# A change to a kernel

A Trainium2 kernel in raw Bass. Each change is traced through the code before it is run; then its result is given, and at the end why.

## The inputs

The reference program's inputs, by name, type and shape:

~~~text
x: float32 [8, 256, 128]
ctx_1024: float32 [8, 256, 128]
mask_Bx1xSxS2_ik1: int32 [8, 1, 256, 256]
mask_1x1xSxS2_ik0: int32 [1, 1, 256, 256]
g_xattn: float32 [4]
g_ffn: float32 [4]
L0_xattn_Wq: float32 [128, 128]
L0_xattn_Wk: float32 [128, 128]
L0_xattn_Wv: float32 [128, 128]
L0_ffn_gate_wi: float32 [128, 512]
L0_ffn_gate_bi: float32 [512]
L0_ffn_gate_wo: float32 [512, 128]
L0_ffn_gate_bo: float32 [128]
L0_ffn_exp_wi: float32 [8, 128, 512]
L0_ffn_exp_bi: float32 [8, 512]
L0_ffn_exp_wo: float32 [8, 512, 128]
L0_ffn_exp_bo: float32 [8, 128]
L1_xattn_adj: float32 [256, 256]
L1_xattn_Wq: float32 [128, 128]
L1_xattn_bq: float32 [128]
L1_xattn_Wk: float32 [128, 128]
L1_xattn_bk: float32 [128]
L1_xattn_Wv: float32 [128, 128]
L1_xattn_bv: float32 [128]
L1_xattn_Wo: float32 [128, 128]
L1_xattn_bo: float32 [128]
L1_ffn_w1: float32 [512, 128]
L1_ffn_b1: float32 [512]
L1_ffn_w2: float32 [128, 512]
L1_ffn_b2: float32 [128]
L2_xattn_wq: float32 [128, 128]
L2_xattn_wk: float32 [128, 128]
L2_xattn_wv: float32 [128, 128]
L2_xattn_wo: float32 [128, 128]
L2_xattn_bo: float32 [128]
L2_ffn_Wg: float32 [8, 128]
L2_ffn_W1: float32 [8, 256, 128]
L2_ffn_b1: float32 [8, 256]
L2_ffn_A1: float32 [8, 16, 128]
L2_ffn_B1: float32 [8, 256, 16]
L2_ffn_W2: float32 [8, 128, 256]
L2_ffn_b2: float32 [8, 128]
L2_ffn_A2: float32 [8, 16, 256]
L2_ffn_B2: float32 [8, 128, 16]
L2_ffn_W3: float32 [8, 256, 128]
L2_ffn_b3: float32 [8, 256]
L2_ffn_A3: float32 [8, 16, 128]
L2_ffn_B3: float32 [8, 256, 16]
L3_xattn_wi: float32 [128, 64]
L3_xattn_Wo: float32 [1024, 128]
L3_xattn_bo: float32 [128]
L3_ffn_Wm: float32 [128, 128]
L3_ffn_bm: float32 [128]
L3_ffn_expert_emb: float32 [16, 16]
L3_ffn_W1: float32 [16, 16, 64]
L3_ffn_b1: float32 [16, 64]
L3_ffn_W2: float32 [16, 64, 16]
L3_ffn_b2: float32 [16, 16]
L3_ffn_Wo: float32 [128, 128]
L3_ffn_bo: float32 [128]
~~~

## The kernel

This version passes the check below. Parts that the changes do not touch are left out, as marked.

~~~python
import math
import concourse.bass as bass
from concourse import mybir
from contextlib import ExitStack
P = 128
BATCH, S, D = 8, 256, 128
NB = 2
TURNS = BATCH // NB
NT = NB * S // P
T = NT * P
H, DH = 16, 8
X_PARTS = (0, 0, 1, 1, 0, 2)
Y_PARTS = (0, 1, 0, 1, 2, 0)
NSEG = len(X_PARTS)
# ... lines 15 to 21 left out
E0, F0 = 8, 512
NC0 = F0 // P
N0 = NC0 * (E0 + 1)
RING = 3
# ... lines 26 to 29 left out
H3, E3, HD3, I3 = 8, 16, 16, 64
KS3 = NSEG * HD3
NEP = E3 * I3 // P
N3 = 2 * NEP
# ... lines 34 to 37 left out
NEG = -1.0e30
# ... lines 39 to 42 left out
    order = []
# ... lines 44 to 54 left out
    while any(t is not None for t in due):
# ... lines 56 to 76 left out
class Chain:
    def __init__(self, eng, sem):
        self.eng, self.sem, self.n = eng, sem, 0
    def __call__(self, ins):
        self.n += 1
        ins.then_inc(self.sem, 1)
        self.eng.wait_ge(self.sem, self.n)
# ... lines 84 to 88 left out
def flamingo(nc, A, out, turns=TURNS):
    f32, bf16, i32, u32 = mybir.dt.float32, mybir.dt.bfloat16, mybir.dt.int32, mybir.dt.uint32
    ALU, ACT, AX = mybir.AluOpType, mybir.ActivationFunctionType, mybir.AxisListType
    order = steps(turns)
    ctx = ExitStack()
    with ctx:
        def sb(name, shape, dt=f32):
            return ctx.enter_context(nc.sbuf_tensor(name, shape, dt))
        W = {}
# ... lines 98 to 100 left out
        ring = sb("l0_ring", [P, RING, 2, F0])
# ... lines 102 to 106 left out
        l0_exp_bo = sb("l0_exp_bo", [E0, P])
# ... lines 108 to 120 left out
        xT = [sb(f"xT{s}", [P, T]) for s in range(2)]
        cT = [sb(f"cT{s}", [P, T]) for s in range(2)]
# ... lines 123 to 127 left out
        m1 = sb("m1", [P, NT, S], i32)
        bfull = sb("bfull", [P, NT, S])
        b1q = sb("b1q", [P, 2, NT, S], bf16)
        qS = sb("qS", [P, NK, T], bf16)
        kS = sb("kS", [P, NK, T], bf16)
        kf = sb("kf", [P, T])
        qp = sb("qp", [P, 3, T], bf16)
        kp = sb("kp", [P, 3, T], bf16)
# ... lines 136 to 138 left out
        nmT = sb("nmT", [P, T], bf16)
        rc = sb("rc", [P, NT, H])
        att = sb("att", [P, NT, D])
        attT = sb("attT", [P, T])
        qf = attT
        pT = sb("pT", [P, NPB, 2 * T])
        oT = sb("oT", [P, 4, T])
# ... lines 146 to 153 left out
        hT = sb("hT", [P, 2, NC0, T])
        hid3 = hT[:].rearrange("p a c k -> p (a c) k")
        ex = sb("ex", [P, 4, T])
        rl = sb("rl", [P, 4, T])
# ... lines 158 to 172 left out
        qhT = kb[:, NT * F0:].rearrange("p (t c k) -> p t c k", t=NT, c=NC0)
        gates = sb("gates", [P, 32, E3])
        gb = gates[:].rearrange("p r e -> p (r e)").bitcast(bf16)
        qx = gb[:, 0:T].rearrange("p (t d) -> p t d", t=NT)
        qxT = gb[:, T:2 * T]
# ... lines 178 to 180 left out
        GT = rl[:, 3, :]
        part3 = rl[:, 0:2, :]
        sums3 = rl[:, 2:4, :]
        gate3 = sb("gate3", [P, 4, T])
        qp3 = gate3[:].rearrange("p n k -> p (n k)").bitcast(bf16)[:, 0:3 * T].rearrange("p (n k) -> p n k", n=3)
        qh3 = acc[:].rearrange("p t d -> p (t d)")
        rest3 = lg
        st3 = ex[:].rearrange("p j k -> p (j k)").bitcast(bf16).rearrange("p (h k) -> p h k", h=H3)
        gate_rows = nc.dram_tensor("f3_gate_rows", [P, T], f32).ap()
        homes = {"hT": hT[:].rearrange("p a c k -> p (a c k)"), "qP": qS[:].rearrange("p j k -> p (j k)").bitcast(f32),
                 "kP": kS[:].rearrange("p j k -> p (j k)").bitcast(f32), "rl": rl[:].rearrange("p a k -> p (a k)"),
                 "m1": m1[:].rearrange("p t k -> p (t k)").bitcast(f32), "ex": ex[:].rearrange("p a k -> p (a k)"),
                 "y": lg, "vfree": bfull[:].rearrange("p t k -> p (t k)"), "pT": pT[:].rearrange("p n k -> p (n k)"),
# ... lines 194 to 200 left out
        wo_sum = homes["oT"][:, F0:F0 + (E0 + 1) * P].rearrange("p (e d) -> p e d", d=P)
# ... lines 202 to 205 left out
        def sem(name):
            if name not in sems:
                sems[name] = ctx.enter_context(nc.semaphore(name))
            return sems[name]
# ... lines 210 to 222 left out
        def before(job, kind):
            jobs = [pair[kind] for pair in order if pair[kind] is not None]
            n = jobs.index(job)
            return jobs[n - 1] if n else None
        def attention_over(eng, job):
            last = before(job, 0)
            if last is not None:
                eng.wait_ge(*of("x_done", last[0], 8, 2 * last[1] + 1))
        def experts_over(eng, job):
# ... lines 232 to 237 stand in the diff
            eng.wait_ge(set_up, 5)
        block = ctx.enter_context(nc.Block())
        @block.gpsimd
        def _(pool):
            step = Chain(pool, sem("pool_step"))
            step(pool.memset(mhalf[:], -0.5))
            for row in (32, 96):
                step(pool.memset(kS[row:row + 32, :, :], 1.0))
            step(pool.memset(vA[:], 0.0))
            step(pool.memset(vA[:, :, :, DH:DH + 1], 1.0))
            pool.wait_ge(sem("setup_loaded"), 16 * len(SETUP_WEIGHTS))
            wo = [W["l0_wo"][:, e, :] for e in range(E0)] + [W["l0_wo8"]]
            for e in range(E0 + 1):
                part = [wo[e][:, fc * P:(fc + 1) * P] for fc in range(NC0)]
                step(pool.tensor_tensor(wo_sum[:, e, :], part[0], part[1], ALU.add))
                for fc in range(2, NC0):
                    step(pool.tensor_tensor(wo_sum[:, e, :], wo_sum[:, e, :], part[fc], ALU.add))
            pool.engine_nop().then_inc(sem("wo_sum"), 1)
            for dst, src in ((l2_bias_q, W["mask0_q"]), (l2_bias_k, W["mask0_k"])):
                step(pool.tensor_scalar(dst[:], src, 0.0, NEG, ALU.is_equal, ALU.mult))
            end_setup(pool)
            roots = [0, 0]
            def root(i):
                s = i % 2
# ... lines 262 to 282 stand in the diff
                step(pool.tensor_tensor(kf[:], kf[:], kp[:, 0, :], ALU.subtract))
                step(pool.tensor_copy(kp[:, 1, :], kf[:]))
                pool.tensor_tensor(kp[:, 2, :], kf[:], kp[:, 1, :], ALU.subtract).then_inc(sem("kp"), 1)
            def attention(i, a):
                yield 1.0
                if a == 3:
                    root(i)
                else:
                    attention_over(pool, (i, a))
# ... lines 292 to 302 stand in the diff
                    root(i)
# ... lines 304 to 314 stand in the diff
                            pool.tensor_tensor(sums3[:, a, :], sums3[:, a, :], part3[:, done % 2, :], ALU.add)\
                                .then_inc(sem("f3_acc"), 1)
                            done += 1
            for at, ff in order:
                play(attention(*at) if at else None, experts(*ff) if ff else None)
        @block.tensor
        def _(pe):
            pe.wait_ge(sem("setup_loaded"), 16 * len(SETUP_WEIGHTS))
            for m, (a, b) in enumerate((("l2_a1", "l2_b1"), ("l2_a3", "l2_b3"))):
# ... lines 324 to 338 left out
            for e in range(E0):
                last = pe.matmul(ps[0:E0, 5, 0:P], W["pick"][:, e, :], wo_sum[:, e + 1, :],
                                 start=e == 0, stop=e == E0 - 1)
# ... lines 342 to 350 left out
            def start_attention(i, a):
                attention_over(pe, (i, a))
# ... lines 353 to 361 left out
            def attention(i, a):
# ... lines 363 to 375 left out
                def scores_for_max(sl, n):
                    b, j = divmod(n, NK)
                    bias = {0: [], 1: [b1q[:, 0, 2 * b:2 * b + 2, :], b1q[:, 1, 2 * b:2 * b + 2, :]],
                            2: [l2_bias_q[:]]}[a]
                    for g in range(HP):
                        for k, part in enumerate(bias):
                            pe.matmul(bank(sl + g), ident_b[:], part.rearrange("p t k -> p (t k)"), start=k == 0,
                                      stop=False, skip_group_check=True)
                    for qt in range(2):
                        for g in range(HP):
                            row, at = 64 * g, b * S + qt * P
                            last = pe.matmul(bank(sl + g)[:, qt * S:(qt + 1) * S],
                                             qS[row:row + KS, j, at:at + P],
                                             kS[row:row + KS, j, b * S:(b + 1) * S],
                                             start=not bias, stop=True, skip_group_check=bool(bias))
# ... lines 391 to 397 left out
                def scores_for_exp(sl, v):
                    b, j = divmod(v, NK)
                    if j == 0:
                        pe.wait_ge(sem(f"shift_{b}"), 16 * HP * (m + 1))
                    bias = [l2_bias_k[:]] if a == 2 else []
                    for g in range(HP):
                        for part in bias:
                            pe.matmul(bank(sl + g), ident_b[:], part.rearrange("p t k -> p (t k)"), start=True,
                                      stop=False, skip_group_check=True)
                    for kt in range(2):
                        for g in range(HP):
                            row, at = 64 * g, b * S + kt * P
                            last = pe.matmul(bank(sl + g)[:, kt * S:(kt + 1) * S],
                                             kS[row:row + KX, j, at:at + P],
                                             qS[row:row + KX, j, b * S:(b + 1) * S],
                                             start=not bias, stop=True, skip_group_check=bool(bias))
                    last.then_inc(sem("s2"), 1)
                def values(w):
                    b, jj = divmod(w, NK // 2)
# ... lines 417 to 440 left out
                for name in ("k_stack", "q_stack"):
                    pe.wait_ge(sem(name), 16 * HP * NSEG * (m + 1))
                pe.wait_ge(*upto("vf", m, 1))
                if a == 1:
                    pe.wait_ge(sem("b1q_ready"), i + 1)
# ... lines 446 to 462 left out
                if a:
                    yield END + 3.0
                    pe.wait_ge(*upto("att_part", m, NB))
# ... lines 466 to 523 left out
            def selu_experts(i):
                s, g = i % 2, N0 * i
                def quarter(q):
                    e, t = divmod(q, NT)
                    if t == 0:
                        pe.wait_ge(sem("f0_h"), g + NC0 * (e + 1))
# ... lines 530 to 535 left out
                    last.then_inc(sem("f0_out"), 1)
# ... lines 537 to 539 left out
                for n in range(N0 + 5):
                    yield SLOT_0 * n
                    if n < N0:
                        e, fc = divmod(n, NC0)
                        k = (E0 + 1) * i + e
                        if fc == 0:
                            pe.wait_ge(sem(f"l0_in_{k % RING}"), 16 * (k // RING + 1))
# ... lines 547 to 550 left out
                    if n >= 6:
                        e, part = divmod(n - 6, NC0)
# ... lines 553 to 557 left out
                pe.wait_ge(sem("f0_act"), g + N0)
# ... lines 559 to 649 left out
            def head_experts(i):
# ... lines 651 to 661 left out
                def first(n):
                    k, h = divmod(n, 4)
                    a, ep = divmod(k, NEP)
                    if n == 0:
                        pe.wait_ge(sem("f3_stack"), 16 * NSEG * (i + 1))
                    if n >= 2:
                        pe.wait_ge(sem("f3_mid"), g + n - 1)
                    pe.matmul(bank(5 + n % 2), w1s[:, ep * P:(ep + 1) * P], st3[0:KS3, 4 * a + h, :],
                              start=True, stop=True).then_inc(sem("f3_in"), 1)
                def second(k):
                    pe.wait_ge(sem("f3_mid"), g + 4 * k + 4)
                    if k:
                        pe.wait_ge(sem("f3_prod"), N3 * i + k)
                    else:
                        pe.wait_ge(sem("f3_gT"), i + 1)
# ... lines 677 to 688 left out
                for k in range(N3):
                    yield 30.0 + 3.0 * k
                    second(k)
                    for n in range(4 * (k + 2), min(4 * (k + 3), 4 * N3)):
                        yield 30.5 + 3.0 * k + 0.6 * (n % 4)
                        first(n)
                yield 33.0 + 3.0 * N3
                pe.wait_ge(sem("f3_acc"), (N3 - 2) * (i + 1))
# ... lines 697 to 706 left out
        def _(act):
# ... lines 708 to 717 left out
            def attention(i, a):
# ... lines 719 to 724 left out
                if a == 1:
                    ins = act.activation(kf[:], bank(0), ACT.Identity, bias=W["l1_bk"][:])
# ... lines 727 to 738 left out
                if a == 1:
                    ins = act.activation(qf[:], bank(3), ACT.Identity, bias=q_bias[:], scale=SC)
# ... lines 741 to 748 left out
                for k, (kind, v) in enumerate(slots):
# ... lines 750 to 774 left out
            def class_attention(i):
# ... lines 776 to 783 left out
                yield 17.0
                act.wait_ge(sem("l3_max"), i + 1)
                for t in range(NT):
                    act.activation(ex3[:, t, :], bank(t // 2)[:, (t % 2) * S:(t % 2 + 1) * S], ACT.Exp,
                                   bias=colsa[:, 0, t:t + 1], accum_out=colsa[:, 1, t:t + 1])\
                       .then_inc(sem("l3_exp"), 1)
                yield 26.0
                act.wait_ge(sem("l3_pT_ps"), 2 * i + 1)
                act.activation(pT[:, 1, 0:T], bank(2), ACT.Copy).then_inc(sem("l3_pT_act"), 1)
                yield END + 14.0
# ... lines 794 to 807 stand in the diff
            def bit_layer(i):
                yield 7.0
                act.wait_ge(sem("f1_qxT_ps"), i + 1)
                act.activation(qxT, bank(7).bitcast(bf16)[:, 0:T], ACT.Copy).then_inc(sem("f1_qxT"), 1)
                yield 12.0
                for t in range(NT):
                    act.wait_ge(sem("f1_y"), NT * i + t + 1)
                    act.activation(hh[:, t, :], hT[:, 0, t, :], ACT.Gelu).then_inc(sem("f1_gelu"), 1)
                    act.wait_ge(sem("f1_gelu"), NT * i + t + 1)
                    act.activation(hT[:, 1, t, :], hh[:, t, :], ACT.Square, accum_out=cols[:, 0, t:t + 1])\
# ... lines 818 to 823 left out
            def silu_experts(i):
# ... lines 825 to 828 left out
                for n in range(N2):
# ... lines 830 to 833 left out
                    act.activation(ex[:, n % 2, :], bank(5), ACT.Silu,
                                   bias=W["l2_bias1"][:, n:n + 1]).then_inc(sem("f2_silu"), 1)
# ... lines 836 to 838 left out
            def head_experts(i):
                g = 4 * N3 * i
                yield 1.0
                act.wait_ge(sem("f3_h_ps"), i + 1)
                act.activation(qh3, bank(5), ACT.Identity, bias=W["l3_bm"][:]).then_inc(sem("f3_h"), 1)
# ... lines 844 to 846 left out
                for n in range(4 * N3):
                    yield (15.4 + 0.8 * n) if n < 8 else 31.0 + 3.0 * (n // 4 - 2) + 0.6 * (n % 4)
                    act.wait_ge(sem("f3_in"), g + n + 1)
                    if n >= 8:
                        act.wait_ge(sem("f3_out"), N3 * i + n // 4 - 1)
                    ep = (n // 4) % NEP
                    act.activation(hid3[:, n % 8, :], bank(5 + n % 2), ACT.Gelu, bias=W["l3_b1"][:, ep:ep + 1])\
# ... lines 854 to 859 left out
        def _(dve):
            step = Chain(dve, sem("dve_step"))
            dve.wait_ge(sem("setup_loaded"), 16 * len(SETUP_WEIGHTS))
            for n, name in enumerate(("l1_w1", "l1_w2")):
                step(dve.tensor_reduce(wsum[:, n:n + 1], W[name], AX.X, ALU.add, apply_absolute_value=True))
            dve.engine_nop().then_inc(sem("wsum_ready"), 1)
            dve.tensor_scalar(l0_exp_bias[:], W["l0_bi"][:], math.log(ALPHA), None, ALU.add)
            dve.tensor_scalar(q_bias[:], W["l1_bq"][:], SC, None, ALU.mult)
            w = W["l3_w1"]
            step(dve.tensor_copy(w1s[:], w))
            step(dve.scalar_tensor_tensor(w, w1s[:], W["less"][0:KS3, 0:1], w, ALU.mult, ALU.add))
            step(dve.tensor_copy(w1s[:], w))
            step(dve.scalar_tensor_tensor(w, w1s[:], W["less"][0:KS3, 1:2], w, ALU.mult, ALU.add))
            dve.tensor_copy(w1s[:], w)
            dve.tensor_reduce(wo3[:], W["l3_wo"].rearrange("p n d -> p d n"), AX.X, ALU.add)
            for m, name in enumerate(("l2_w1", "l2_w3")):
                dve.wait_ge(sem("lora"), m + 1)
                w = W[name][:].rearrange("p e h -> p (e h)")
                dve.tensor_tensor(w, w, ps[:, 4 * m:4 * m + 4, :].rearrange("p n k -> p (n k)"), ALU.add)\
# ... lines 879 to 881 left out
            dve.tensor_tensor(w, w, ps[:, 0:4, :].rearrange("p n k -> p (n k)"), ALU.add)
            dve.wait_ge(sem("colsum"), 1)
            dve.scalar_tensor_tensor(l0_gate_bo[:], bank(4, P), -LAMBDA * ALPHA, W["l0_gbo"], ALU.mult, ALU.add)
            dve.scalar_tensor_tensor(l0_exp_bo[:], ps[0:E0, 5, 0:P], -LAMBDA * ALPHA, W["l0_ebo"],
                                     ALU.mult, ALU.add)
            dve.wait_ge(sem("wabs"), 1)
            step(dve.tensor_scalar(wmean[:], bank(6, 2), 1.0 / (D * F0), 1e-5, ALU.mult, ALU.max))
            step(dve.reciprocal(wscale[:], wmean[:]))
            for n, (name, dst) in enumerate((("l1_w1", w1q), ("l1_w2", w2q))):
                step(dve.tensor_scalar(W[name], W[name], wscale[:, n:n + 1], -1.0, ALU.mult, ALU.max))
                step(dve.tensor_scalar(W[name], W[name], 1.0, MAGIC, ALU.min, ALU.add))
                step(dve.tensor_scalar(dst[:], W[name], -MAGIC, None, ALU.add))
            dve.wait_ge(sem("tg_ready"), 1)
            dve.tensor_scalar(tgl[:], tg[:, 4:5], LAMBDA, None, ALU.mult)
# ... lines 896 to 901 left out
            def statistics(i, src):
# ... lines 903 to 909 left out
                dve.tensor_scalar(vare[s][:], mv[s][:, :, 1], EPS, None, ALU.add).then_inc(sem(f"var_ready_{s}"), 1)
            def normal(i, src):
                s = i % 2
                root(i)
                for t in range(NT):
                    ins = dve.tensor_scalar(xn[s][:, t, :], src[:, t, :], mv[s][:, t, 0:1], rstd[s][:, t:t + 1],
                                            ALU.subtract, ALU.mult)
                ins.then_inc(sem(f"xn_ready_{s}"), 1)
            def add_to_x(i, n, src, gate):
                s = i % 2
                dve.scalar_tensor_tensor(x[s][:], src, gate, x[s][:], ALU.mult, ALU.add)\
                   .then_inc(sem(f"x_done_{s}"), 1)
                dve.wait_ge(*of("x_done", i, 8, n))
            def add_projected(i, n, banks_, bias, gate, to):
                to = to.rearrange("p (t d) -> p t d", t=NT)
                step(dve.tensor_tensor(to, banks_.rearrange("p (t d) -> p t d", t=NT),
                                       bias[:].unsqueeze(1).to_broadcast([P, NT, D]), ALU.add))
                add_to_x(i, n, to, tg[:, gate:gate + 1])
            def attention(i, a):
# ... lines 929 to 955 left out
                dve.tensor_tensor(qp[:, 2, :], rest_a, qp[:, 1, :], ALU.subtract).then_inc(sem("qp"), 1)
                def maxima(sl, n):
# ... lines 958 to 962 left out
                    if j == NK - 1:
# ... lines 964 to 966 left out
                        dve.scalar_tensor_tensor(parts[:, :, :, 1, :], row, CAP, parts[:, :, :, 0, :], ALU.min,
                                                 ALU.subtract).then_inc(sem("max_parts"), 1)
                def add_bias(sl, v):
# ... lines 970 to 973 left out
                    dve.tensor_tensor(both, both, full, ALU.add).then_inc(sem("biased"), 1)
# ... lines 975 to 988 left out
                for k, (kind, n) in enumerate(slots):
# ... lines 990 to 993 left out
                    if kind == "exp":
                        if a == 1:
                            if n == 0:
                                dve.wait_ge(sem("bfull_ready"), i + 1)
# ... lines 998 to 1005 left out
                if a == 0:
                    dve.wait_ge(*upto("att_part", m, NB))
# ... lines 1008 to 1016 left out
            def class_attention(i):
# ... lines 1018 to 1040 left out
                dve.tensor_copy(pT[:, 1, T:2 * T], bank(3)).then_inc(sem("l3_pT_dve"), 1)
# ... lines 1042 to 1066 left out
            def expert_weights(done, i):
# ... lines 1068 to 1071 left out
                dve.tensor_tensor(gw[:], oh[:, 0], oh[:, 1], ALU.add).then_inc(sem(done), 1)
# ... lines 1073 to 1098 left out
            def selu_experts(i):
                s, g = i % 2, N0 * i
                lgv = lg.rearrange("p (t d) -> p t d", t=NT)
                def gate():
                    dve.wait_ge(sem("f0_out"), g + NT)
                    dve.scalar_tensor_tensor(lgv, bank(7).rearrange("p (t d) -> p t d", t=NT), LAMBDA,
                                             l0_gate_bo[:].unsqueeze(1).to_broadcast([P, NT, D]),
                                             ALU.mult, ALU.add).then_inc(sem("f0_out_read"), NT)
# ... lines 1107 to 1115 left out
                for n in range(N0 + 6):
                    yield SLOT_0 * n + 1.6
                    e, part = divmod(n - 9, NC0)
                    if part == 0 and e == 0:
                        gate()
                    if part == 0 and e >= 1:
                        dve.wait_ge(sem("f0_out"), g + NT * (e + 1))
# ... lines 1123 to 1126 left out
                    if n < N0:
                        e, fc = divmod(n, NC0)
                        dve.wait_ge(sem("f0_act"), g + n + 1)
                        if fc == 0 and e >= 2:
                            dve.wait_ge(sem("f0_out"), g + NT * (e - 1))
                        dve.scalar_tensor_tensor(hT[:, e % 2, fc, :], ex[:, n % 4, :], ALPHA, rl[:, n % 4, :],
                                                 ALU.min, ALU.add).then_inc(sem("f0_h"), 1)
                yield SLOT_0 * (N0 + 8)
                dve.wait_ge(sem("f0_out_read"), g + N0)
# ... lines 1136 to 1138 left out
            def bit_layer(i):
# ... lines 1140 to 1146 left out
                for t in range(NT):
                    yield 10.0 + t
                    dve.wait_ge(sem("f1_h_ps"), NT * i + t + 1)
                    dve.scalar_tensor_tensor(hT[:, 0, t, :], bank(5 + t % 2), cols[:, 6, t:t + 1], W["l1_b1"][:],
                                             ALU.mult, ALU.add).then_inc(sem("f1_y"), 1)
# ... lines 1152 to 1158 left out
                for t in range(NT):
                    ins = dve.scalar_tensor_tensor(y[:, t, :], bank(7)[:, t * P:(t + 1) * P], cols[:, 6, t:t + 1],
                                                   W["l1_b2"][:], ALU.mult, ALU.add)
                step(ins)
                add_to_x(i, 4, y[:], tg[:, 5:6])
            def silu_experts(i):
# ... lines 1165 to 1171 left out
                dve.tensor_tensor(tws[:], mx8[:, 0:NT, 1], mx8[:, 0:NT, 0], ALU.subtract)\
# ... lines 1173 to 1175 left out
                step(dve.tensor_scalar(tws[:], tw[:, :, 1], 1.0, None, ALU.add))
                step(dve.reciprocal(tw[:, :, 0], tws[:]))
                step(dve.tensor_tensor(tw[:, :, 1], tw[:, :, 1], tw[:, :, 0], ALU.mult))
                chosen()
                expert_weights("f2_gate", i)
                for n in range(N2 + 3):
                    yield SLOT_2 * n + 2.0
                    if n < N2:
                        e, hc = divmod(n, NH2)
# ... lines 1185 to 1188 left out
                        dve.scalar_tensor_tensor(hT[:, e % 2, hc, :], bank(6), W["l2_bias3"][:, n:n + 1],
                                                 ex[:, n % 2, :], ALU.add, ALU.mult).then_inc(sem("f2_g"), 1)
# ... lines 1191 to 1200 left out
                step(dve.scalar_tensor_tensor(x[s][:], acc[:], tg[:, 6:7], x[s][:], ALU.mult, ALU.add))
# ... lines 1202 to 1204 left out
            def head_experts(i):
                yield 2.0
                dve.wait_ge(sem("f3_h"), i + 1)
                step(dve.tensor_copy(qp3[:, 0, :], qh3))
                step(dve.tensor_tensor(rest3, qh3, qp3[:, 0, :], ALU.subtract))
                step(dve.tensor_copy(qp3[:, 1, :], rest3))
                step(dve.tensor_tensor(qp3[:, 2, :], rest3, qp3[:, 1, :], ALU.subtract))
                dve.engine_nop().then_inc(sem("f3_parts"), 1)
# ... lines 1213 to 1219 left out
                dve.tensor_tensor(rl[:, 0, :].rearrange("p (r e) -> p r e", e=E3), lgv,
                                  mx8[:, :, 0:1].to_broadcast([P, 32, E3]), ALU.subtract)\
# ... lines 1222 to 1228 left out
                for k in range(2):
                    ins = dve.tensor_tensor(oh16[:, k], W["iota"][:].unsqueeze(1).to_broadcast([P, 32, E3]),
                                            ixf[:, :, k:k + 1].to_broadcast([P, 32, E3]), ALU.is_equal)
                step(ins)
                step(dve.tensor_tensor(oh16[:, 0], oh16[:, 0], oh16[:, 1], ALU.add))
                dve.wait_ge(sem("f3_exp"), i + 1)
                step(dve.tensor_reduce(gsum[:], gates[:], AX.X, ALU.add))
                step(dve.reciprocal(gsum[:], gsum[:]))
                step(dve.tensor_tensor(gates[:], gates[:], oh16[:, 0], ALU.mult))
                raw = gates[:].rearrange("p (n g) (q e) -> p n g q e", g=4, e=2)
                scale = gsum[:].rearrange("p (n g) -> p n g", g=4).unsqueeze(3).to_broadcast([P, 8, 4, NEP])
                for e in range(2):
                    dve.tensor_tensor(gates3[:, :, :, :, e], raw[:, :, :, :, e], scale, ALU.mult)\
# ... lines 1242 to 1244 left out
                dve.tensor_copy(GT, bank(7)).then_inc(sem("f3_gT"), 1)
                done = 0
                for k in range(N3):
                    yield 30.8 + 3.0 * k
                    a, ep = divmod(k, NEP)
                    n = N3 * i + k
                    dve.wait_ge(sem("f3_out"), n + 1)
                    dve.wait_ge(sem(f"f3_gate_in_{k % 4}"), 16 * (n // 4 + 1))
                    if ep and done >= 2:
                        dve.wait_ge(sem("f3_acc"), (N3 - 2) * i + done - 1)
                    to = part3[:, done % 2, :] if ep else sums3[:, a, :]
                    dve.scalar_tensor_tensor(to, bank(7), W["l3_b2"][:, ep:ep + 1], gate3[:, k % 4, :],
                                             ALU.add, ALU.mult).then_inc(sem("f3_prod"), 1)
                    done += ep > 0
                yield 35.0 + 3.0 * N3
                dve.wait_ge(sem("f3_o_ps"), i + 1)
                add_projected(i, 8, bank(5), W["l3_fbo"], 7, lg)
            layers = (selu_experts, bit_layer, silu_experts, head_experts)
            for at, ff in order:
                play((attention(*at) if at[1] < 3 else class_attention(at[0])) if at else None,
                     layers[ff[1]](ff[0]) if ff else None)
        @block.sync
        def _(sp):
            for name in SETUP_WEIGHTS:
                sp.dma_start(W[name] if name in SETUP_ONLY else W[name][:], A[name]).then_inc(sem("setup_loaded"), 16)
            rest = [name for name in WEIGHTS if name not in SETUP_WEIGHTS and name != "l0_wio"]
# ... lines 1271 to 1285 stand in the diff
                sp.dma_start(cr[:], cv[:, i * NT:(i + 1) * NT, :]).then_inc(sem("ctx_loaded"), 16)
            context_in(0)
# ... lines 1288 to 1294 stand in the diff
            sp.wait_ge(sem("weights_loaded"), 16 * len(rest))
            sp.sem_inc(set_up, 1)
            sp.wait_ge(set_up, 5)
# ... lines 1298 to 1306 stand in the diff
                    sp.wait_ge(*upto("s2", m - 1, 2 * NK))
                for n, part in enumerate(Y_PARTS):
                    for g in range(HP):
                        row = 64 * g + DH * n
                        sp.dma_start(kS[row:row + DH, :, :], kp[64 * g:64 * g + 64, part, :])\
                          .then_inc(sem("k_stack"), 16)
                yield 10.0
                sp.wait_ge(*upto("qp", m, 1))
                for n, part in enumerate(X_PARTS):
                    for g in range(HP):
# ... lines 1317 to 1327 stand in the diff
                        yield times[k] + 1.0
                        sp.wait_ge(*upto("nmT", m, b + 1))
                        for g in range(HP):
                            row = 64 * g + KS
                            sp.dma_start(qS[row:row + 2, :, b * S:(b + 1) * S],
                                         nmT[2 * NK * g:2 * NK * (g + 1), b * S:(b + 1) * S])\
                              .then_inc(sem(f"shift_{b}"), 16)
                if a == 0 and i + 1 < turns:
# ... lines 1336 to 1366 stand in the diff
                    sp.wait_ge(sem(f"stored_{i % 2}"), 16 * (i // 2 + 1))
                    sp.sem_inc(sem(f"x_free_{i % 2}"), 1)
            for at, ff in order:
                play(attention(*at) if at and at[1] < 3 else None, experts(*ff) if ff else None)
SLOT_0, SLOT_2 = 2.2, 4.2
WEIGHTS = {
    "ident": ([P, P], "f"), "ones": ([P, P], "f"), "pick": ([P, E0, E0], "f"), "iota": ([P, E3], "f"),
    "g": ([P, 8], "f"),
    "l0_wq": ([P, P], "f"), "l0_wk": ([P, P], "f"), "l0_wv": ([P, P], "f"),
# ... lines 1376 to 1379 left out
    "adj_q": ([P, 2, S], "f"), "adj_k": ([P, 2, S], "f"), "mask0_q": ([P, 2, S], "i"), "mask0_k": ([P, 2, S], "i"),
    "l0_wio": ([E0 + 1, P, 2 * F0], "f"), "l0_bi": ([P, (E0 + 1) * NC0], "f"),
    "l0_wo": ([P, E0, F0], "f"), "l0_wo8": ([P, F0], "f"),
    "l0_gbo": ([P, P], "f"), "l0_ebo": ([E0, P], "f"),
# ... lines 1384 to 1395 left out
SETUP_ONLY = {
    "l1_w1": ("m1", 0), "l1_w2": ("m1", F0), "l2_a1": ("hT", 0), "l2_b1": ("hT", E2 * P),
# ... lines 1398 to 1404 left out
def layout(I):
# ... lines 1406 to 1411 left out
    o = {"ident": np.eye(P, dtype=f), "ones": np.ones((P, P), f),
         "pick": np.repeat(np.eye(E0, dtype=f)[None], P, 0), "iota": rows(np.arange(E3, dtype=f))}
# ... lines 1414 to 1416 left out
    for a, (q, k, v) in enumerate((("Wq", "Wk", "Wv"), ("Wq", "Wk", "Wv"), ("wq", "wk", "wv"))):
        for name, w in (("q", q), ("k", k), ("v", v)):
            o[f"l{a}_w{name}"] = I[f"L{a}_xattn_{w}"].T if name == "v" else by_row(I[f"L{a}_xattn_{w}"]).T
    o["l1_wo"], o["l2_wo"] = I["L1_xattn_Wo"].T, I["L2_xattn_wo"].T
    o["l1_bq"], o["l1_bk"] = by_row(I["L1_xattn_bq"]), by_row(I["L1_xattn_bk"])
    o["l1_bv"], o["l1_bo"], o["l2_bo"] = rows(I["L1_xattn_bv"]), rows(I["L1_xattn_bo"]), rows(I["L2_xattn_bo"])
    o["adj_q"], o["adj_k"] = tiles(I["L1_xattn_adj"]), tiles(I["L1_xattn_adj"].T)
    m0 = I["mask_1x1xSxS2_ik0"][0, 0]
    o["mask0_q"], o["mask0_k"] = tiles(m0), tiles(m0.T)
    m1 = I["mask_Bx1xSxS2_ik1"][:, 0]
    o["mask1_q"] = m1.reshape(BATCH * S, S)
    o["mask1_k"] = m1.transpose(0, 2, 1).reshape(BATCH * S, S)
# ... lines 1429 to 1431 left out
    o["l0_bi"] = bi.reshape(-1, P).T
    by_part = wo.reshape(E0 + 1, NC0, P, P).transpose(0, 2, 1, 3).reshape(E0 + 1, P, F0)
    o["l0_wio"] = np.concatenate([wi, by_part], 2)
    o["l0_wo"], o["l0_wo8"] = by_part[0:E0].transpose(1, 0, 2), by_part[E0]
    o["l0_gbo"], o["l0_ebo"] = rows(I["L0_ffn_gate_bo"]), I["L0_ffn_exp_bo"]
    o["l1_w1"], o["l1_b1"] = I["L1_ffn_w1"].T, rows(I["L1_ffn_b1"])
    o["l1_w2"] = I["L1_ffn_w2"].T.reshape(NC0, P, P).transpose(1, 0, 2).reshape(P, F0)
    o["l1_b2"] = rows(I["L1_ffn_b2"])
    o["l2_wg"] = I["L2_ffn_Wg"].T
    for n in "13":
# ... lines 1442 to 1444 left out
        o[f"l2_bias{n}"] = I["L2_ffn_b" + n].reshape(-1, P).T
# ... lines 1446 to 1452 left out
    o["l3_wm"] = I["L3_ffn_Wm"].reshape(P, H3, HD3).transpose(0, 2, 1).reshape(P, P)
    o["l3_bm"] = I["L3_ffn_bm"].reshape(H3, HD3).T.reshape(P, 1)
    emb = np.zeros((HD3, H3, H3, E3), f)
# ... lines 1456 to 1458 left out
    o["l3_w1"] = np.tile(I["L3_ffn_W1"].transpose(1, 0, 2).reshape(HD3, E3 * I3), (NSEG, 1))
    less = np.zeros((P, 2), f)
    for n, part in enumerate(Y_PARTS):
        less[HD3 * n:HD3 * (n + 1), 0:part] = -1.0
    o["less"] = less
    o["l3_b1"] = I["L3_ffn_b1"].reshape(NEP, P).T
    w2 = np.zeros((2, I3, NEP, 2, HD3), f)
# ... lines 1466 to 1468 left out
    b2 = np.broadcast_to(I["L3_ffn_b2"].reshape(NEP, 2, HD3)[None], (4, NEP, 2, HD3))
    o["l3_b2"] = b2.transpose(0, 2, 3, 1).reshape(P, NEP)
    fo = np.broadcast_to(I["L3_ffn_Wo"].reshape(2, 4, 1, HD3, P), (2, 4, 2, HD3, P))
# ... lines 1472 to 1474 left out
def kernel(**inputs):
# ... lines 1476 to 1480 left out
    A = {k: nc.dram_tensor("in_" + k, v.shape, mybir.dt.from_np(v.dtype), kind="ExternalInput").ap()
         for k, v in arrays.items()}
    out = nc.dram_tensor("out_x", (BATCH * S, D), mybir.dt.float32, kind="ExternalOutput").ap()
    flamingo(nc, A, out)
    r = run(nc, [{"in_" + k: v for k, v in arrays.items()}], core_ids=[0])
    return r.results[0]["out_x"].reshape(BATCH, S, D)
~~~

## The check

Each version is built for the chip and then run in the instruction-level simulator with its race detector on. The run must end, and the outputs must be finite and agree with the reference within bounds. A version can fail by a data race, a semaphore race, a deadlock, NaN or inf, wrong values, a read of memory that it has not written, or a refusal by the build. The simulator fills memory that was never written with NaN and refuses most reads of bytes that still belong to an earlier tile. The race detector takes semaphore waits and drains, with what follows from them, as order. Queue order serves between TensorE's matmuls and transposes, except in the row-tile case below; on another engine it does not order a compute instruction's write after an earlier compute instruction's read, whatever the distance. It also counts as data races, when nothing orders them, two engines on one PSUM bank and 32-partition quadrant, reads included; two matmuls from different row tiles of one tiling mode into one bank and quadrant; and two Pool instructions in which different Q7 cores both read or both write the same 16 partitions, the cores being counted from each operand's start partition. A wait on an engine's compute instruction covers its earlier compute instructions. Most reads of SBUF or PSUM bytes last written under another tensor's name are refused, padding included.

## Change 1, to the kernel above

~~~diff
--- before.py
+++ after.py
@@ -232,6 +232,9 @@
             last = before(job, 1)
             if last is not None:
                 eng.wait_ge(*of("x_done", last[0], 8, 2 * last[1] + 2))
+        def expert_in(eng, k):
+            eng.dma_start(ring[:, k % RING], A["l0_wio"][k % (E0 + 1)].rearrange("p (a b) -> p a b", a=2))\
+               .then_inc(sem(f"l0_in_{k % RING}"), 16)
         set_up = sem("set_up")
         def end_setup(eng):
             eng.drain().then_inc(set_up, 1)
@@ -262,21 +265,23 @@
                 roots[s] += 1
                 pool.wait_ge(sem(f"var_ready_{s}"), roots[s])
                 pool.tensor_tensor(rstd[s][:], vare[s][:], mhalf[:], ALU.pow).then_inc(sem(f"rstd_ready_{s}"), 1)
-            def biases(i):
-                for side, adj in ((0, W["adj_q"]), (1, W["adj_k"])):
-                    pool.wait_ge(sem("masks_loaded"), 16 * (2 * i + side + 1))
-                    pool.tensor_scalar(bfull[:], m1[:], 0.0, NEG, ALU.is_equal, ALU.mult)\
-                        .then_inc(sem("mask_read"), 1)
-                    pool.wait_ge(sem("mask_read"), 2 * i + side + 1)
-                    for b in range(NB):
-                        step(pool.tensor_tensor(bfull[:, 2 * b:2 * b + 2, :], bfull[:, 2 * b:2 * b + 2, :],
-                                                adj[:], ALU.add))
-                    if side == 0:
-                        step(pool.tensor_copy(b1q[:, 0], bfull[:]))
-                        step(pool.tensor_tensor(bfull[:], bfull[:], b1q[:, 0], ALU.subtract))
-                        step(pool.tensor_copy(b1q[:, 1], bfull[:]))
-                        pool.engine_nop().then_inc(sem("b1q_ready"), 1)
-                pool.engine_nop().then_inc(sem("bfull_ready"), 1)
+            mq = A["mask1_q"].rearrange("(n p) k -> p n k", p=P)
+            mk = A["mask1_k"].rearrange("(n p) k -> p n k", p=P)
+            def mask_in(i, side):
+                pool.dma_start(m1[:], (mq, mk)[side][:, i * NT:(i + 1) * NT, :]).then_inc(sem("masks_loaded"), 16)
+            def bias(i, side):
+                pool.wait_ge(sem("masks_loaded"), 16 * (2 * i + side + 1))
+                step(pool.tensor_scalar(bfull[:], m1[:], 0.0, NEG, ALU.is_equal, ALU.mult))
+                for b in range(NB):
+                    step(pool.tensor_tensor(bfull[:, 2 * b:2 * b + 2, :], bfull[:, 2 * b:2 * b + 2, :],
+                                            (W["adj_q"], W["adj_k"])[side][:], ALU.add))
+                if side:
+                    pool.engine_nop().then_inc(sem("bfull_ready"), 1)
+            def query_bias(i):
+                step(pool.tensor_copy(b1q[:, 0], bfull[:]))
+                step(pool.tensor_tensor(bfull[:], bfull[:], b1q[:, 0], ALU.subtract))
+                step(pool.tensor_copy(b1q[:, 1], bfull[:]))
+                pool.engine_nop().then_inc(sem("b1q_ready"), 1)
             def keys(m):
                 pool.wait_ge(*upto("kf", m, 1))
                 step(pool.tensor_copy(kp[:, 0, :], kf[:]))
@@ -292,11 +297,33 @@
                     root(i)
                     yield 3.0
                     keys(place(i, a))
-                    if a == 1:
-                        yield 6.0
-                        biases(i)
+                    if i % 2 and a == 0:
+                        yield 10.0
+                        mask_in(i - 1, 0)
+                        yield 14.0
+                        bias(i - 1, 0)
+                        mask_in(i - 1, 1)
+                        yield 24.0
+                        query_bias(i - 1)
+                        yield 32.0
+                        bias(i - 1, 1)
+                    if a == 1 and i % 2 == 0:
+                        yield 10.0
+                        mask_in(i + 1, 0)
+                    if a == 1 and i % 2:
+                        yield 5.0
+                        bias(i, 0)
+                        mask_in(i, 1)
+                        yield 12.0
+                        query_bias(i)
+                        yield 22.0
+                        bias(i, 1)
                 yield END + 8.0
                 root(i)
+            spread_rows = gate_rows.rearrange("(k r) t -> k r t", r=8)
+            def gate_in(i, k):
+                pool.dma_start(gate3[:, k % 4, :], spread_rows[k].unsqueeze(1).to_broadcast([8, HD3, T]))\
+                    .then_inc(sem(f"f3_gate_in_{k % 4}"), 16)
             def experts(i, n):
                 yield 0.0
                 if n == 1:
@@ -304,11 +331,26 @@
                     yield 16.0
                     root(i)
                 if n == 3:
+                    yield 5.0
+                    pool.wait_ge(sem("f3_parts"), i + 1)
+                    for k, part in enumerate(X_PARTS):
+                        pool.dma_start(st3[HD3 * k:HD3 * (k + 1), :, :], qp3[:, part, :])\
+                            .then_inc(sem("f3_stack"), 16)
+                    yield 26.0
+                    pool.wait_ge(sem("f3_stack"), 16 * NSEG * (i + 1))
+                    pool.wait_ge(sem("f3_gT"), i + 1)
+                    pool.dma_start(gate_rows, GT).then_inc(sem("f3_rows_out"), 16)
+                    pool.wait_ge(sem("f3_rows_out"), 16 * (i + 1))
                     done = 0
+                    for k in range(4):
+                        gate_in(i, k)
                     for k in range(N3):
+                        yield 31.0 + 3.0 * k
                         a, ep = divmod(k, NEP)
+                        if k + 4 < N3:
+                            pool.wait_ge(sem("f3_prod"), N3 * i + k + 1)
+                            gate_in(i, k + 4)
                         if ep:
-                            yield 31.0 + 3.0 * k
                             pool.wait_ge(sem("f3_prod"), N3 * i + k + 1)
                             if done:
                                 pool.wait_ge(sem("f3_acc"), (N3 - 2) * i + done)
@@ -794,14 +836,26 @@
                 norm_T(i, LN_OF_FFN[3])
             def selu_experts(i):
                 g = N0 * i
-                for n in range(N0):
+                for n in range(N0 + 4):
                     yield SLOT_0 * n + 1.0
+                    e, part = divmod(n - 9, NC0)
+                    k = (E0 + 1) * i + e + RING
+                    if part == 0 and e >= 0 and k < (E0 + 1) * turns:
+                        act.wait_ge(sem("f0_out"), g + NT * (e + 1))
+                        expert_in(act, k)
+                    if n >= N0:
+                        continue
                     act.wait_ge(sem("f0_in"), g + n + 1)
                     if n >= 4:
                         act.wait_ge(sem("f0_h"), g + n - 3)
                     act.activation(ex[:, n % 4, :], bank(5 + n % 2), ACT.Exp, bias=l0_exp_bias[:, n:n + 1])
                     act.activation(rl[:, n % 4, :], bank(5 + n % 2), ACT.Relu, bias=W["l0_bi"][:, n:n + 1])\
                        .then_inc(sem("f0_act"), 1)
+                yield SLOT_0 * (N0 + 6) + 0.5
+                k = (E0 + 1) * i + E0 + RING
+                if k < (E0 + 1) * turns:
+                    act.wait_ge(sem("f0_out"), g + N0)
+                    expert_in(act, k)
                 yield SLOT_0 * (N0 + 6) + 1.0
                 act.wait_ge(sem("f0_gT_ps"), i + 1)
                 act.activation(gT, ps[0:8, 6, :], ACT.Copy).then_inc(sem("f0_gT"), 1)
@@ -1271,15 +1325,9 @@
             for name in rest:
                 source = A[name].bitcast(bf16) if WEIGHTS[name][1] == "b" else A[name]
                 sp.dma_start(W[name][:], source).then_inc(sem("weights_loaded"), 16)
-            spread_rows = gate_rows.rearrange("(k r) t -> k r t", r=8)
             xv = A["x"].rearrange("(n p) d -> p n d", p=P)
             cv = A["ctx"].rearrange("(n p) d -> p n d", p=P)
             ov = out.rearrange("(n p) d -> p n d", p=P)
-            mq = A["mask1_q"].rearrange("(n p) k -> p n k", p=P)
-            mk = A["mask1_k"].rearrange("(n p) k -> p n k", p=P)
-            def expert_in(k):
-                sp.dma_start(ring[:, k % RING], A["l0_wio"][k % (E0 + 1)].rearrange("p (a b) -> p a b", a=2))\
-                  .then_inc(sem(f"l0_in_{k % RING}"), 16)
             def x_in(i):
                 sp.dma_start(xn[i % 2][:], xv[:, i * NT:(i + 1) * NT, :]).then_inc(sem(f"x_loaded_{i % 2}"), 16)
             def context_in(i):
@@ -1288,7 +1336,7 @@
             x_in(0)
             x_in(1)
             for k in range(RING):
-                expert_in(k)
+                expert_in(sp, k)
             for s in range(2):
                 sp.sem_inc(sem(f"x_free_{s}"), 1)
             sp.wait_ge(sem("setup_loaded"), 16 * len(SETUP_WEIGHTS))
@@ -1298,9 +1346,6 @@
             def attention(i, a):
                 m = place(i, a)
                 yield 0.0
-                if a == 1:
-                    attention_over(sp, (i, a))
-                    sp.dma_start(m1[:], mq[:, i * NT:(i + 1) * NT, :]).then_inc(sem("masks_loaded"), 16)
                 yield 4.0
                 sp.wait_ge(*upto("kp", m, 1))
                 if m:
@@ -1317,11 +1362,6 @@
                         row = 64 * g + DH * n
                         sp.dma_start(qS[row:row + DH, :, :], qp[64 * g:64 * g + 64, part, :])\
                           .then_inc(sem("q_stack"), 16)
-                if a == 1:
-                    yield 12.0
-                    sp.wait_ge(sem("mask_read"), 2 * i + 1)
-                    sp.wait_ge(sem("masks_loaded"), 16 * (2 * i + 1))
-                    sp.dma_start(m1[:], mk[:, i * NT:(i + 1) * NT, :]).then_inc(sem("masks_loaded"), 16)
                 slots, times = slots_of(grouped(i, a))
                 for k, (kind, b) in enumerate(slots):
                     if kind == "shift":
@@ -1336,31 +1376,11 @@
                     sp.wait_ge(sem("cT_ps"), i + 1)
                     context_in(i + 1)
             def experts(i, n):
-                if n == 0:
-                    for e in range(E0 + 1):
-                        yield SLOT_0 * (NC0 * e + 11)
-                        k = (E0 + 1) * i + e + RING
-                        if k < (E0 + 1) * turns:
-                            sp.wait_ge(sem("f0_out"), N0 * i + NT * (e + 1))
-                            expert_in(k)
                 if n == 3:
-                    yield 5.0
-                    sp.wait_ge(sem("f3_parts"), i + 1)
-                    for k, part in enumerate(X_PARTS):
-                        sp.dma_start(st3[HD3 * k:HD3 * (k + 1), :, :], qp3[:, part, :]).then_inc(sem("f3_stack"), 16)
+                    yield 20.0
                     if i + 2 < turns:
+                        sp.wait_ge(sem("f3_parts"), i + 1)
                         x_in(i + 2)
-                    yield 26.0
-                    sp.wait_ge(sem("f3_stack"), 16 * NSEG * (i + 1))
-                    sp.wait_ge(sem("f3_gT"), i + 1)
-                    sp.dma_start(gate_rows, GT).then_inc(sem("f3_rows_out"), 16)
-                    sp.wait_ge(sem("f3_rows_out"), 16 * (i + 1))
-                    for k in range(N3):
-                        yield 28.0 if k < 4 else 31.2 + 3.0 * (k - 4)
-                        if k >= 4:
-                            sp.wait_ge(sem("f3_prod"), N3 * i + k - 3)
-                        sp.dma_start(gate3[:, k % 4, :], spread_rows[k].unsqueeze(1).to_broadcast([8, HD3, T]))\
-                          .then_inc(sem(f"f3_gate_in_{k % 4}"), 16)
                     yield 36.0 + 3.0 * N3
                     sp.wait_ge(*of("x_done", i, 8, 8))
                     sp.dma_start(ov[:, i * NT:(i + 1) * NT, :], x[i % 2][:]).then_inc(sem(f"stored_{i % 2}"), 16)
~~~

### Trace

1. Hunks in order.
- `expert_in(eng, k)` becomes a shared helper over `ring` and `l0_in_*`.
- Pool: `biases` is split into `mask_in`, `bias` and `query_bias` over m1, bfull and b1q. `mask_read` disappears. The mask DMAs move from the SP queue to Pool, part of them one attention job earlier.
- Pool `experts`, n == 3: takes over the st3 stack DMAs, `gate_rows`, and `gate_in` into gate3.
- ACT `selu_experts`: issues the ring refills, with its loop extended to N0+4.
- SP: loses all of these and keeps `x_in(i + 2)`, now at 20.0 behind `f3_parts`.

2. Ring indices. RING=3, NC0=4, N0=36, E0+1=9. In ACT, `divmod(n - 9, NC0)` gives e=-1 with part 0 at n=5, which `e >= 0` rejects. n=9 gives e=0 and k=9i+3; n=13 gives e=1; n=37 gives e=7, inside range(40). The tail handles e=8 with k=9i+11. All nine refills are issued once, in rising k. For the last turn, k=27+e+3 stays below 36 up to e=5, and the tests drop the rest.

3. Could a refill overwrite a slot still in use? k=9i+e+3 shares its slot with expert 9i+e. ACT waits `f0_out` at g+4(e+1), which PE raises once per quarter of expert e. Matmuls complete in program order, so both halves of the slot have been read. The wait sits directly before `expert_in(act, k)`. `l0_in_0` goes to 16 from SP, then to 32 from ACT. The second increment comes only after PE passed its wait for 16, so no wait can be met by a different increment.

4. Could ACT, now blocked on `f0_out`, starve PE? At n=9 ACT sits at 20.8. PE issues quarters from n=6, so expert 0's are due by n=9 at 19.8. They need `f0_h` g+4, which follows from ACT's n=3. In a middle trip, n=13, quarters 4 to 7 need bank 7 read by the DVE's `gate()` at n=9, which needs only `f0_out` g+4. PE's wait for e=3 at n=12 needs k=3, issued by ACT at n=9; e=4 at n=16 needs ACT's n=13. For the last, the DVE's wait for e=8 is at n=41, while PE's loop ends at n=40, and ACT's wait is at 2.2*42+0.5=92.9. Lines 553 to 557, the exact quarter placement, are left out, but the DVE's own waits at n=9+4e bracket it. No cycle shows.

5. Mask counts. The job order comes from `steps`, which is left out. The two x slots and `before` fit (0,0),(1,0),(0,1),(1,1), and so on. The sequence is then mask_in(0,0), (0,1) in job (1,0); (1,0) in job (0,1); (1,1) in job (1,1). `bias(i, side)` waits 16*(2i+side+1) = 16, 32, 48, 64, the same order. Each load is issued after Pool has waited for the previous one, so only one is in flight on the semaphore.

6. Does a mask DMA hit m1 while it is being read? The only printed reader is the `tensor_scalar` in `bias`, now inside `step`, which makes Pool wait for its completion before `mask_in(i, 1)`. mask_in(i+1,0) in job (even,1) follows bias(i,1) of the previous job, also stepped. The setup weights in m1 (`l1_w1`, `l1_w2`) were consumed before the `set_up` barrier. The `mask_read` waits were SP's and Pool's own, and both are gone with the increments. Closed.

7. bfull and b1q. In job (1,1), bias(1,0) at 5.0 overwrites bfull, which the DVE's `add_bias` read in job (0,1), and query_bias(1) overwrites b1q, which PE read there. `attention_over(pool, (i, a))` at 1.0 waits for that job's attention `x_done`, which comes after the last attention reads. For job (i odd,0) the earlier readers are further back still. bias(·,1) overwrites bfull only after the stepped `query_bias`. `b1q_ready` and `bfull_ready` each rise once per turn, in turn order, as PE and DVE expect with i+1.

8. Deadlock around the late bias(i,1) at 22.0? In job (1,1) beside expert job (0,1), Pool has `root` at 16.0 before it. That waits for a `var_ready` from the DVE. If the DVE met its `bfull_ready` wait before producing that variance, both would stop. The DVE's wait stands at exp slot 0, behind max slots, a maximum pass and a shift DMA. The bit layer's first products are at 10 to 13, and the root was already placed at 16. The slot times are left out, so this is not closed completely. The slots before them likely put the exponentials well after 16. For even turns both biases are built one job earlier.

9. Pool's n == 3 stack. st3 aliases ex, and qp3 covers the first part of gate3. Pool waits `f3_parts` i+1, raised by the DVE after stepped copies, just as SP did, then issues six DMAs of 128 rows. Before gate3 is rewritten it waits `f3_stack` 96(i+1), so qp3 has been read. GT goes out after `f3_gT`; `f3_rows_out` is waited in full before `gate_in` reads the DRAM rows, so the unordered-DMA rule in the Trainium skill's DMA page is met.

10. Gate slots. NEP=8, N3=16. k=0..3 load first. At trip k=0 Pool waits `f3_prod` 16i+1, then loads k=4 into slot 0, just read by product 0. k=11 loads 15; k=12 loads none. Each slot gets four loads a turn, matching 16*(n//4+1). sums3[:,1] overlays GT, but the DVE writes it at k=8, after waiting for gate loads that follow `f3_rows_out`. `f3_acc` counts are unchanged. The next turn's gate_rows write follows `f3_gT`, which the DVE issues after all gate waits.

11. Can Pool, blocked at 26.0, hold up attention? Beside n == 3 stand job (odd,3) or (2,0), where Pool's printed work is root and keys by 3.0, then a root at END+8. Neither has mask work. PE's `second(0)` at 30.0 needs `f3_gT`, so the DVE raises it near that time with no Pool help in between.

12. Operand legality. The Pool DMAs neither cast nor transpose: m1 is loaded as int32, st3 is bf16 to bf16, gate rows are fp32. The Trainium skill's DMA page allows plain DMAs from GpSimd and from ACT. Descriptor counts are a few hundred each. Partition steps are only in dim 0 on the SBUF side.

13. SP leftovers. Its a == 1 `attention_over` is gone, but the stack DMA waits for `kp`, raised by Pool after its own `attention_over`. `x_in(i + 2)` keeps its `f3_parts` wait.

14. Weighing. No failure was found. The riskiest access is the early bfull/b1q rewrite, closed by `attention_over(pool, (i, a))`. Remaining doubt is the hidden slot times behind step 8 and the hidden job order. The forecast is a pass.

Verdict before the run: it passes the check (chance of passing: 82 in 100).

### Result

The version passed the check. It also gave the right result on a Trainium2 chip.

## Why change 1 passed

A near version failed with a data race:

~~~text
RaceCondition: Single-core race (core 0)
WRITE(l0_ring) without proper synchronization with prior op WRITE(l0_ring) that updates l0_in_1 to 64, but this WRITE only waited on l0_in_1 >= 48. Both are SDMA packets (numbered per (queue, engine) ring, over the whole run, in the order their producers registered them): prior is packets on HWDGE queue of Activation (qActDynamicHW) engines 0,1,2,3,4,5,6,7,8,9,10,11,12,13,14,15 (#7 on engine 0); current is packets on HWDGE queue of Activation (qActDynamicHW) engines 0,1,2,3,4,5,6,7,8,9,10,11,12,13,14,15 (#8 on engine 0): same ring (engine 0), but no packet from #7 up to (not including) #8 carr [cut]
[cut]
~~~

From that version to this one (the hunks that bear on the fault; 4 others are left out):

~~~diff
--- before.py
+++ after.py
@@ -834,8 +853,8 @@
                        .then_inc(sem("f0_act"), 1)
                 yield SLOT_0 * (N0 + 6) + 0.5
-                for k in ((E0 + 1) * i + E0 - 1 + RING, (E0 + 1) * i + E0 + RING):
-                    if k < (E0 + 1) * turns:
-                        act.wait_ge(sem("f0_out"), g + NT * (k - RING - (E0 + 1) * i + 1))
-                        expert_in(act, k)
+                k = (E0 + 1) * i + E0 + RING
+                if k < (E0 + 1) * turns:
+                    act.wait_ge(sem("f0_out"), g + N0)
+                    expert_in(act, k)
                 yield SLOT_0 * (N0 + 6) + 1.0
                 act.wait_ge(sem("f0_gT_ps"), i + 1)
~~~

The change could most easily have broken in the ring refills, now split between a loop and a tail on Activation. With `range(N0 + 4)` and `divmod(n - 9, NC0)`, the loop issues e = 0 at n = 9 through e = 7 at n = 37. The tail must therefore add only e = 8, and `k = (E0 + 1) * i + E0 + RING` does so.

The near version's tail ran over `E0 - 1 + RING` and `E0 + RING`, and its loop stands outside the difference. In turn 0 it issued k = 10 twice. Since 10 % 3 = 1, both copies went to slot 1. `l0_in_1` counts k = 1, 4, 7, 10 as 16, 32, 48, 64.

The message fits: the prior write takes `l0_in_1` to 64, the current one waited only for 48. Counting from 0, #7 is k = 10 from the loop and #8 its repeat. Both waited for the same `f0_out` count, 4 * 8, which orders readers of k = 7 but not the first copy's landing.

The deciding rule is from the message and the Trainium skill's DMA page: sharing a queue does not order two DMAs that write the same bytes; a completion wait does. In the passing code, each refill waits for `f0_out` of the expert in that slot, which PE reaches only after its `l0_in_*` wait.

The trace in hindsight. The forecast was right. Step 2 decided it: e = 7 at n = 37 inside range(40), e = 8 in the tail, "All nine refills are issued once". That is exactly the count the near version broke. Step 3 supplied the ordering through `f0_out` and PE's wait on `l0_in_*`.



Steps 5, 8 and 11 rest on a job order and pairing guessed from the left-out `steps`; step 8 also on left-out slot times, and step 4 on quarter placement in left-out lines. The pass settles step 8's open deadlock doubt, and the hidden-order doubt, for this input and schedule; the chip run gave the right result too.

To carry over. When refills are moved to another queue and split between a loop and a tail, list the index each trip issues and confirm that every index appears once, since a repeat writes the same slot with no wait on the first copy's completion semaphore.
